# A change to a kernel

A Trainium2 kernel in raw Bass. Each change is traced through the code before it is run; then its result is given, and at the end why.

## The inputs

From the reference program:

~~~python
kernel_name = 'mk_seq_postln_d1_jaxref_r8_4de9b0'
~~~

The reference program's inputs, by name, type and shape:

~~~text
L0_attn_x: float32 [8, 512, 128]
L0_attn_w_qkv: float32 [3072, 128]
L0_attn_w_out: float32 [128, 1024]
L0_attn_b_out: float32 [128]
L0_attn_ln_g: float32 [64]
L0_attn_ln_b: float32 [64]
L0_attn_w1: float32 [16, 64]
L0_attn_b1: float32 [16]
L0_attn_w2: float32 [1, 16]
L0_attn_b2: float32 [1]
L0_ffn_g1: float32 [128]
L0_ffn_Wq: float32 [128, 128]
L0_ffn_Wdkv: float32 [128, 64]
L0_ffn_Wuk: float32 [64, 128]
L0_ffn_Wuv: float32 [64, 128]
L0_ffn_Wo: float32 [128, 128]
L0_ffn_g2: float32 [128]
L0_ffn_gate_w: float32 [128, 8]
L0_ffn_w1: float32 [8, 128, 256]
L0_ffn_w2: float32 [8, 256, 128]
~~~

## The kernel

This version passes the check below. Parts that the changes do not touch are left out, as marked.

~~~python
from contextlib import ExitStack
import numpy as np
import concourse.bass as bass
from concourse import mybir
ALU = mybir.AluOpType
ACT = mybir.ActivationFunctionType
AX = mybir.AxisListType.X
F32 = mybir.dt.float32
F32R = mybir.dt.float32r
BF16 = mybir.dt.bfloat16
NEG_MAX = float(np.finfo(np.float32).min)
ds = bass.ds
B, T, D = 8, 512, 128
P = 128
C = T // P
NC = B * C
H, DH = 16, 64
INNER = H * DH
NI = INNER // P
TOPK = 32
HB = P // TOPK
NH = B // HB
GH = 16
GR0 = 32
LN_EPS = 1e-5
RMS_EPS = 1e-6
MH, MD = 16, 8
LAT = 64
NG = MH // 4
R = 32
SHIFT = 3 * MD
NE, EH = 8, 256
# ... lines 33 to 35 left out
        self.eng, self.sem, self.n, self.base = eng, sem, 0, 0
# ... lines 37 to 40 left out
def head_at(k):
    return 2 * (k % (H // 2)) + k // (H // 2)
def gated_attention(nc, keep, x, xT, wqkvT, woutT, b_out, ln_g, ln_b, w1gT, b1g, w2gT, b2g):
    X, ident, SR, delta = keep["X"], keep["ident"], keep["SR"], keep["delta"]
    ctx = ExitStack()
    with ctx:
        def sb(name, shape, dt=F32):
# ... lines 48 to 56 stand in the diff
        wmean = sb("wmean", [P, 2])
        Wc = sb("Wc", [P, DH])
        w1raw = sb("w1raw", [P, 64])
# ... lines 60 to 70 left out
        selb = sb("selb", [B, B, P])
# ... lines 72 to 98 stand in the diff
        bank = [ctx.enter_context(nc.psum_tensor(f"a{i}", [P, 512], F32)) for i in range(8)]
        ld_gate, ld_zero, ld_x, ld_w = sem("ld_gate"), sem("ld_zero"), sem("ld_x"), sem("ld_w")
        ld_xT = [sem(f"ld_xT{j}") for j in range(4)]
        ld_wq = sem("ld_wq")
        zeroed, consts = sem("zeroed"), sem("consts")
        wc_ready, cb_ps = sem("wc_ready"), sem("cb_ps")
        f_ps, f_sb, g_ps, g_used, std_ready, hpre, gelu, sc_ps = (
# ... lines 106 to 116 stand in the diff
        block = ctx.enter_context(nc.Block())
        @block.sync
        def _(sp):
            sp.dma_start(WQKV[:, 0:INNER], wqkvT[:, 0:INNER]).then_inc(ld_wq, 16)
            sp.dma_start(gcol[0:DH, :], ln_g).then_inc(ld_gate, 16)
            sp.dma_start(gcol[DH:P, :], ln_g).then_inc(ld_gate, 16)
# ... lines 123 to 142 left out
        def _(pool):
# ... lines 144 to 150 left out
            own(pool.memset(w2sel[:, :, :], 0.0))
# ... lines 152 to 158 stand in the diff
            own(pool.memset(ones64[DH:P, GR0:GR0 + GH], 1.0 / DH))
            own(pool.affine_select(out=ident[:, :], in_=ident[:, :], compare_op=ALU.not_equal, fill=1.0, base=0,
                               pattern=[[-1, P]], channel_multiplier=1))
            own(pool.affine_select(out=selb[:, :, :], in_=selb[:, :, :], compare_op=ALU.not_equal, fill=1.0, base=0,
                               pattern=[[-1, B], [0, P]], channel_multiplier=1))
            own(pool.affine_select(out=selh[:, :, :], in_=selh[:, :, :], compare_op=ALU.is_ge, fill=0.0, base=0,
                                   pattern=[[1, NH * P]], channel_multiplier=-TOPK))
            own(pool.affine_select(out=selh[:, :, :], in_=selh[:, :, :], compare_op=ALU.is_ge, fill=0.0,
                               base=TOPK - 1, pattern=[[-1, NH * P]], channel_multiplier=TOPK))
            own(pool.iota(iota32[:, :], pattern=[[1, TOPK]], base=0, channel_multiplier=0,
                      allow_small_or_imprecise_dtypes=True))
# ... lines 170 to 178 stand in the diff
            own(pool.affine_select(out=keep["identb"][:, :], in_=keep["identb"][:, :], compare_op=ALU.not_equal,
                               fill=1.0, base=0, pattern=[[-1, P]], channel_multiplier=1))
            for at in (0, T - P):
                tri = keep["maskb"][:, at:at + P]
# ... lines 183 to 199 stand in the diff
                                       base_all[:, b, :].unsqueeze(1).broadcast_to([P, C, D]), ALU.add))
        @block.tensor
        def _(pe):
            mm = nc.tensor.matmul
# ... lines 204 to 245 left out
            pe.wait_ge(ld_x, 16)
            pe.wait_ge(gr_ready, 1)
            pe.wait_ge(w1_scaled, 1)
            for b in range(B):
                o = (2 * TOPK + 1) * (b % HB)
# ... lines 251 to 319 stand in the diff
            own = Chain(act, act_own)
            for j in range(B // 2):
# ... lines 322 to 324 left out
                A(Fc[:, j % 2, :], bank[j % 2][:, :], ACT.Copy).then_inc(f_sb, 1)
# ... lines 326 to 338 left out
            A(wqkv[:, D:3 * D], bank[5][:, 0:2 * D], ACT.Identity, scale=g1c[:, :]).then_inc(w1_scaled, 1)
            own(A(wqkv[:, 0:D], wqkv[:, 0:D], ACT.Identity, scale=g1c[:, :]))
            own(A(w1raw, w1raw, ACT.Identity, scale=g2c[:, :]))
            A(keep["w1h"][:, :, :], w1raw, ACT.Copy).then_inc(w1_high, 1)
# ... lines 343 to 378 stand in the diff
            own = Chain(dve, dve_own)
# ... lines 380 to 427 left out
            V_.memset(GR[:, :, 2 * TOPK:], 1.0 / T).then_inc(gr_ready, 1)
            dve.wait_ge(sr_ps, 1)
# ... lines 430 to 536 stand in the diff
        upto = 2 * NE if e == NE - 2 else min(2 * NE, 2 * e + 3)
        units += [("hidden", k) for k in range(sum(u[0] == "hidden" for u in units), upto)] + [("down", e)]
    slots = range(UNIT_FROM, UNIT_FROM + SLOTS)
    placed = []
    for slot, (what, n) in zip(slots, units):
# ... lines 542 to 548 left out
def order_of_trip(b):
    units = expert_units()
    steps = []
# ... lines 552 to 555 left out
        for at, what, n in units:
# ... lines 557 to 559 left out
        for kc, at in enumerate(VALUE_AT):
# ... lines 561 to 567 left out
        for kc, at in enumerate(SELECT_AT):
# ... lines 569 to 572 left out
    for slot in range(SLOTS):
# ... lines 574 to 585 left out
        for after, what, k in AT.get(slot, []):
            put(what, b + after, k)
        steps += START.get((b, slot), [])
        experts(slot, ("hidden", "down"))
    return steps
# ... lines 591 to 597 stand in the diff
        def sb(name, shape, dt=F32):
            return ctx.enter_context(nc.sbuf_tensor(name, shape, dt))
# ... lines 600 to 607 stand in the diff
        qT2 = sb("qT2", [P, 2, T], F32R)
# ... lines 609 to 611 left out
        oT = sb("oT", [P, NG, T])
# ... lines 613 to 623 stand in the diff
        lg, lgx, ex = sb("lg", [P, C, NE]), sb("lgx", [P, C, NE]), sb("ex", [P, C, NE])
        before, equal = sb("before", [P, C, NE, NE]), sb("equal", [P, C, NE, NE])
# ... lines 626 to 643 stand in the diff
        trips = [order_of_trip(b) for b in range(-2, B + 2)]
        order = [step for steps in trips for step in steps]
        in_turn = [step for step in order if step[0] in IN_TURN]
        bank_of = {step: (i % BANKS, i // BANKS) for i, step in enumerate(in_turn)}
        def bank(*step):
            return turns[bank_of[step][0]]
        def is_full(*step):
            return full[bank_of[step][0]]
        def is_free(*step):
            return free[bank_of[step][0]]
        def wait_full(eng, *step):
            eng.wait_ge(is_full(*step), bank_of[step][1] + 1)
        def wait_free(eng, *step):
            eng.wait_ge(is_free(*step), bank_of[step][1] + 1)
# ... lines 658 to 663 left out
        def _(sp):
            for b in range(B):
                sp.wait_ge(s["out_ready"], b + 1)
                sp.dma_start(out_v[:, C * b:C * b + C, :], outb[:, :, :]).then_inc(s["out_done"], 16)
            sp.wait_ge(s["out_done"], 16 * B)
        @block.gpsimd
        def _(pool):
            own = Chain(pool, s["own_pool"])
# ... lines 672 to 690 stand in the diff
                    wait(pool, "pv_done", C * (NG * (b - 1) + n + 1))
                    pool.tensor_copy(va[:, :, 4 * n:4 * n + 4, 0:MD],
                                     vstage[:, b % 2, :, 4 * MD * n:4 * MD * n + 4 * MD].rearrange(
                                         "p c (h m) -> p c h m", m=MD)).then_inc(s["v_placed"], 1)
# ... lines 695 to 697 left out
                    pool.tensor_tensor(r2[:, :], me2[:, :], mhalf[:, 0:C], ALU.pow).then_inc(s["r2_ready"], 1)
# ... lines 699 to 725 left out
                    pool.tensor_tensor(rs3[:, :], ve3[:, :], mhalf[:, 0:C], ALU.pow).then_inc(s["rs3_ready"], 1)
        @block.tensor
        def _(pe):
            mm, tr = nc.tensor.matmul, nc.tensor.transpose
            for step in order:
                what, b, n = step
                if what in IN_TURN:
                    into = bank(*step)
                    if bank_of[step][1]:
                        pe.wait_ge(is_free(*step), bank_of[step][1])
# ... lines 736 to 744 stand in the diff
                    for c in range(C):
                        last = tr(into[:, P * c:P * c + P], xr[:, c, :], ident[:, :])
                    last.then_inc(is_full(*step), 1)
# ... lines 748 to 867 left out
        def _(act):
            A = nc.scalar.activation
            for what, b, n in order:
                u = NG * b + n
                if what in ("nextT", "attnT", "tokensT", "keys", "queries", "again"):
                    wait_full(act, what, b, n)
                    src = bank(what, b, n)
                if what == "normalize":
# ... lines 876 to 883 stand in the diff
                    wait_full(act, "qkv", b, n)
                    src = bank("qkv", b, n)
# ... lines 886 to 948 left out
        def _(dve):
            V = nc.vector
            own = Chain(dve, s["own_dve"])
            for what, b, n in order:
# ... lines 953 to 963 left out
                    V.tensor_tensor(xb, xb, bank("apply", b, 0)[:, :].rearrange("p (c d) -> p c d", d=D),
                                    ALU.add).then_inc(is_free("apply", b, 0), 1)
                elif what == "deviations":
# ... lines 967 to 969 left out
                    last.then_inc(s["st1_ready"], 1)
                elif what == "variances":
                    dve.wait_ge(s["st1_ready"], b + 1)
# ... lines 973 to 989 stand in the diff
                    cs, p = SCORES[i]
                    dve.wait_ge(s["s_ps"], SCORE_STEPS * u + i + 1)
# ... lines 992 to 1021 left out
                    V.tensor_copy(lg[:, :, :], bank("logits", b, 0)[:, 0:C * NE].rearrange("p (c e) -> p c e", e=NE)
                                  ).then_inc(is_free("logits", b, 0), 1)
# ... lines 1024 to 1054 left out
                elif what == "sum":
                    if n == 0:
                        dve.wait_ge(s["comb_ready"], b + 1)
                    wait(dve, "prod_used", NE * b + n - 1)
                    wait_full(dve, "down", b, n)
                    V.tensor_tensor(prod[:, n % 2, :, :], bank("down", b, n)[:, :].rearrange("p (c d) -> p c d", d=D),
                                    comb[:, :, n:n + 1].broadcast_to([P, C, D]), ALU.mult).then_inc(is_free("down", b, n), 1)
                elif what == "norm":
# ... lines 1063 to 1069 stand in the diff
                    V.tensor_scalar(ve3[:, :], mv3[:, :, 1], LN_EPS, None, ALU.add).then_inc(s["ve3_ready"], 1)
                elif what == "result":
                    dve.wait_ge(s["rs3_ready"], b + 1)
# ... lines 1073 to 1076 left out
def program(nc, ins, out):
    with ExitStack() as ctx:
        def sb(name, shape, dt=F32):
            return ctx.enter_context(nc.sbuf_tensor(name, shape, dt))
        keep = {
            "X": sb("X", [P, NC, D]),
            "qs": sb("qs", [P, 2, C, MH, R], F32R),
            "ks": sb("ks", [P, 2, C, MH, R], F32R),
            "ident": sb("ident", [P, P]),
            "identb": sb("identb", [P, P], BF16),
            "maskb": sb("maskb", [P, T], BF16),
            "tri": sb("tri", [P, NE, NE]),
            "SR": sb("SR", [P, NH, T]),
            "delta": sb("delta", [P, NH, D]),
            "va": sb("va", [P, C, MH, R]),
            "w1h": sb("w1h", [P, NE, EH], F32R),
            "w1l": sb("w1l", [P, NE, EH], F32R),
# ... lines 1094 to 1105 stand in the diff
                         (keep["g2c"][:, :], ins["g2"]), (keep["wgate"][:, :], ins["gate_w"]),
# ... lines 1107 to 1147 left out
~~~

## The check

Each version is built for the chip and then run in the instruction-level simulator with its race detector on. The run must end, and the outputs must be finite and agree with the reference within bounds. A version can fail by a data race, a semaphore race, a deadlock, NaN or inf, wrong values, a read of memory that it has not written, or a refusal by the build. The simulator fills memory that was never written with NaN and refuses most reads of bytes that still belong to an earlier tile.

## Change 1, to the kernel above

~~~diff
--- before.py
+++ after.py
@@ -48,9 +48,10 @@
             return ctx.enter_context(nc.sbuf_tensor(name, shape, dt))
         def sem(name):
             return ctx.enter_context(nc.semaphore(name))
+        idle_q, idle_k = (keep[n][:, :, :, :, :].bitcast(F32).rearrange("p a c h r -> p (a c h r)") for n in ("qs", "ks"))
         XT = sb("XT", [P, B * T])
         WQKV = sb("WQKV", [P, 3 * INNER])
-        WOUT = sb("WOUT", [P, NI, D])
+        WOUT, V1 = keep["WOUT"], keep["V1"]
         room = sb("room", [P, 8, T])
         Fc, sq, var, hid = (room[:, 2 * i:2 * i + 2, :] for i in range(4))
         wsum = sb("wsum", [P, DH])
@@ -72,27 +73,21 @@
         selh = sb("selh", [B, NH, P])
         rcol = sb("rcol", [P, 1])
         iota32 = sb("iota32", [P, TOPK])
-        scores = sb("scores", [B, T])
-        cur = sb("cur", [B, 2, T])
+        scores, gv, ones512, mask, pos, slot = (idle_q[0:B, T * i:T * i + T] for i in range(6))
+        cur = idle_q[0:B, 6 * T:8 * T].rearrange("b (i t) -> b i t", i=2)
         top8 = sb("top8", [B, 8])
-        gv = sb("gv", [B, T])
-        ones512 = sb("ones512", [B, T])
-        mask = sb("mask", [B, T])
-        pos = sb("pos", [B, T])
-        slot = sb("slot", [B, T])
         slotT = sb("slotT", [P, B, C])
         gT = sb("gT", [P, B, C])
-        GR = sb("GR", [P, NC, 2 * TOPK + 1])
+        GR = idle_k[:, 0:NC * (2 * TOPK + 1)].rearrange("p (i k) -> p i k", i=NC)
         Xg = sb("Xg", [P, B * TOPK])
         Xc = sb("Xc", [P, B * TOPK])
         xm = sb("xm", [P, B])
-        QK = XT[:, :].rearrange("p (i t) -> p i t", t=B * TOPK)
-        V = sb("V", [P, NH, INNER])
-        S0 = Fc.rearrange("p n (h t) -> p n h t", t=TOPK)
-        mx = sb("mx", [P, NH, 6, H])
-        BD = sb("BD", [P, H, P])
+        QK = [XT[:, 0:2 * NI * P].rearrange("p (i t) -> p i t", t=P), keep["QK1"]]
+        V = [sb("V0", [P, INNER]), V1]
+        S0 = room[:, 0, :].rearrange("p (h t) -> p h t", t=TOPK)
+        OT = room[:, 2:4, :].rearrange("p k (q t) -> p (k q) t", t=P)
         BDT = room[:, 4:8, :].rearrange("p k (q t) -> p (k q) t", t=P)
-        OT = sq.rearrange("p k (q t) -> p (k q) t", t=P)
+        mx = sb("mx", [P, 5, H])
         vmT = sb("vmT", [P, NI, B])
         base = sb("base", [B, D])
         base_all = sb("base_all", [P, B, D])
@@ -106,11 +101,11 @@
             sem(n) for n in ("f_ps", "f_sb", "g_ps", "g_used", "std_ready", "hpre", "gelu", "sc_ps"))
         sc_sb, sig, slot_ready, slotT_ps, slotT_sb, sr_ps, sr_sb, gr_ready = (
             sem(n) for n in ("sc_sb", "sig", "slot_ready", "slotT_ps", "slotT_sb", "sr_ps", "sr_sb", "gr_ready"))
+        qk1_sb, bdT_zero = sem("qk1_sb"), sem("bdT_zero")
         xs_ps, xs_sb, qk_ps, q_sb, k_sb, v_ps, v_sb, vm_ps, vm_sb, base_ps, base_sb = (
             sem(n) for n in ("xs_ps", "xs_sb", "qk_ps", "q_sb", "k_sb", "v_ps", "v_sb", "vm_ps", "vm_sb", "base_ps", "base_sb"))
-        s_ps, s_sb, s_shift, s_exp, em, bd_ready, bdT_ps, bdT_sb, o_ps, o_sb, dl_ps, dl_sb = (
-            sem(n) for n in ("s_ps", "s_sb", "s_shift", "s_exp", "em", "bd_ready", "bdT_ps", "bdT_sb", "o_ps", "o_sb",
-                             "dl_ps", "dl_sb"))
+        s_ps, m_ready, s_shift, s_exp, em, bdT_ready, o_ps, o_sb, dl_ps, all_sb = (
+            sem(n) for n in ("s_ps", "m_ready", "s_shift", "s_exp", "em", "bdT_ready", "o_ps", "o_sb", "dl_ps", "all_sb"))
         ld_next = sem("ld_next")
         wqk_ps, w1_scaled, w1_high = sem("wqk_ps"), sem("w1_scaled"), sem("w1_high")
         dve_own, pool_own, act_own = sem("dve_own"), sem("pool_own"), sem("act_own")
@@ -152,7 +147,7 @@
             own(pool.memset(selb[:, :, :], 0.0))
             own(pool.memset(selh[:, :, :], 1.0))
             own(pool.memset(ones8[:, :], 1.0))
-            own(pool.memset(ones512[:, :], 1.0))
+            own(pool.memset(ones512, 1.0))
             own(pool.memset(keep["mhalf"][:, :], -0.5))
             own(pool.memset(keep["tri"][:, :, :], 1.0))
             own(pool.memset(ones64[0:DH, 0:GH], 1.0 / DH))
@@ -170,9 +165,8 @@
             for a in range(HB):
                 own(pool.iota(rcol[TOPK * a:TOPK * (a + 1), :], pattern=[[0, 1]], base=0, channel_multiplier=1,
                           allow_small_or_imprecise_dtypes=True))
-            own(pool.affine_select(out=keep["tri"][:, :, :], in_=keep["tri"][:, :, :], compare_op=ALU.is_gt, fill=0.0,
-                               base=0, pattern=[[1, NE], [-1, NE]], channel_multiplier=0))
-            pool.memset(BD[:, :, :], 0.0).then_inc(consts, 1)
+            pool.affine_select(out=keep["tri"][:, :, :], in_=keep["tri"][:, :, :], compare_op=ALU.is_gt, fill=0.0,
+                               base=0, pattern=[[1, NE], [-1, NE]], channel_multiplier=0).then_inc(consts, 1)
             pool.wait_ge(consts, 1)
             own(pool.memset(keep["identb"][:, :], 0.0))
             own(pool.memset(keep["maskb"][:, :], 0.0))
@@ -183,17 +177,21 @@
                 own(pool.affine_select(out=tri, in_=tri, compare_op=ALU.is_ge, fill=BIG, base=0, pattern=[[-1, P]],
                                        channel_multiplier=1))
             pool.wait_ge(wc_ready, 2)
-            own(pool.memset(keep["qs"][:, :, :, :, :].bitcast(F32), 0.0))
-            own(pool.memset(keep["ks"][:, :, :, :, :].bitcast(F32), 0.0))
-            own(pool.memset(keep["ks"][:, :, :, :, SHIFT:SHIFT + 2].bitcast(F32), 1.0))
-            pool.wait_ge(gr_ready, 1)
             own(pool.memset(keep["va"][:, :, :, :], 0.0))
             own(pool.memset(keep["va"][:, :, :, MD:MD + 1], 1.0))
+            own(pool.memset(keep["BDT1"], 0.0))
+            pool.wait_ge(gr_ready, 1)
+            pool.memset(BDT, 0.0).then_inc(bdT_zero, 1)
+            pool.wait_ge(bdT_zero, 1)
+            pool.wait_ge(sr_sb, 1)
+            own(pool.memset(keep["qs"][:, :, :, :, :].bitcast(F32), 0.0))
             pool.wait_ge(w1_high, 1)
             own(pool.tensor_tensor(keep["w1l"][:, :, :], keep["w1raw"], keep["w1h"][:, :, :].bitcast(F32),
                                    ALU.subtract))
-            pool.wait_ge(ld_x, 16)
-            pool.wait_ge(base_sb, 2)
+            pool.wait_ge(xs_ps, NH)
+            own(pool.memset(keep["ks"][:, :, :, :, :].bitcast(F32), 0.0))
+            own(pool.memset(keep["ks"][:, :, :, :, SHIFT:SHIFT + 2].bitcast(F32), 1.0))
+            pool.wait_ge(all_sb, 2)
             for b in range(B):
                 ts = slice(C * b, C * b + C)
                 own(pool.tensor_tensor(X[:, ts, :], X[:, ts, :],
@@ -251,69 +249,66 @@
                 for c in range(C):
                     last = mm(bank[4 + b // HB][:, o:o + 2 * TOPK + 1], X[:, C * b + c, :], GR[:, C * b + c, :],
                               start=(c == 0), stop=(c == C - 1))
-            last.then_inc(xs_ps, 1)
+                if b % HB == HB - 1:
+                    last.then_inc(xs_ps, 1)
+            def queries_keys(n, banks):
+                for g in range(4):
+                    for k in range(4):
+                        at = P * (4 * g + k)
+                        last = mm(banks[g][:, P * k:P * k + P], WQKV[:, at:at + P], Xg[:, P * n:P * n + P],
+                                  start=True, stop=True)
+                    last.then_inc(qk_ps, 1)
+            def values(n, banks):
+                for k in range(2):
+                    mm(banks[k][:, :], Xc[:, P * n:P * n + P],
+                       WQKV[:, 2 * INNER + 512 * k:2 * INNER + 512 * k + 512], start=True, stop=True).then_inc(v_ps, 1)
             pe.wait_ge(xs_sb, 1)
             pe.wait_ge(ld_w, 48)
             pe.wait_ge(sr_sb, 1)
-            for i in range(NI):
-                if i >= 4:
-                    pe.wait_ge(q_sb, i - 3)
-                for k in range(2):
-                    n = 2 * i + k
-                    last = mm(bank[i % 4][:, 256 * k:256 * k + 256], WQKV[:, P * n:P * n + P], Xg[:, :],
-                              start=True, stop=True)
-                last.then_inc(qk_ps, 1)
-            for n in range(NH):
-                for k in range(2):
-                    if n == 1:
-                        pe.wait_ge(v_sb, k + 1)
-                    mm(bank[6 + k][:, :], Xc[:, P * n:P * n + P],
-                       WQKV[:, 2 * INNER + 512 * k:2 * INNER + 512 * k + 512], start=True, stop=True).then_inc(v_ps, 1)
+            queries_keys(0, bank[0:4])
+            pe.wait_ge(xs_sb, 2)
             for i in range(NI):
                 last = mm(bank[4][:, B * i:B * i + B], WQKV[:, 2 * INNER + P * i:2 * INNER + P * i + P], xm[:, :],
                           start=True, stop=True)
             last.then_inc(vm_ps, 1)
+            values(0, bank[6:8])
+            pe.wait_ge(q_sb, 2)
+            pe.wait_ge(k_sb, 2)
+            for odd in range(2):
+                rows = slice(DH * odd, DH * odd + DH)
+                for i in range(NI):
+                    for a in range(HB):
+                        at = slice(TOPK * a, TOPK * a + TOPK)
+                        last = mm(bank[odd][at, TOPK * i:TOPK * i + TOPK], QK[0][rows, i, at], QK[0][rows, NI + i, at],
+                                  start=True, stop=True, tile_position=(DH * odd, TOPK * a))
+                last.then_inc(s_ps, 1)
             pe.wait_ge(vm_sb, 1)
             for i in range(NI):
                 mm(bank[5][0:B, 0:D], vmT[:, i, :], WOUT[:, i, :], start=(i == 0), stop=False)
             mm(bank[5][0:B, 0:D], ones8[:, :], bout[:, :], start=False, stop=True).then_inc(base_ps, 1)
+            pe.wait_ge(v_sb, 2)
+            queries_keys(1, [bank[k] for k in (2, 3, 6, 7)])
             pe.wait_ge(base_sb, 1)
             for b in range(B):
                 last = mm(bank[4 + b // 4][:, D * (b % 4):D * (b % 4) + D], selb[:, b, :], base[:, :],
                           start=True, stop=True)
             last.then_inc(base_ps, 1)
-            pe.wait_ge(q_sb, NI // 2)
-            pe.wait_ge(k_sb, NI // 2)
-            pe.wait_ge(v_sb, 4)
-            pe.wait_ge(base_sb, 2)
-            for n in range(NH):
-                for q in range(4):
-                    for k in range(4):
-                        h = head_at(4 * q + k)
-                        rows = slice(DH * (h % 2), DH * (h % 2) + DH)
-                        last = mm(bank[4 * n + q][:, P * k:P * k + P], QK[rows, h // 2, P * n:P * n + P],
-                                  QK[rows, NI + h // 2, P * n:P * n + P], start=True, stop=True)
-                last.then_inc(s_ps, 1)
-            for n in range(NH):
-                pe.wait_ge(bd_ready, n + 1)
-                for q in range(4):
-                    for k in range(4):
-                        last = nc.tensor.transpose(bank[4 * n + q][:, P * k:P * k + P], BD[:, 4 * q + k, :],
-                                                   ident[:, :])
-                    last.then_inc(bdT_ps, 1)
-                pe.wait_ge(bdT_sb, 4 * n + 4)
-                for k in range(H):
-                    h = head_at(k)
-                    i = h // 2
-                    rows = slice(DH * (h % 2), DH * (h % 2) + DH)
-                    last = mm(bank[4 * n + i // 4][rows, P * (i % 4):P * (i % 4) + P], V[:, n, DH * h:DH * h + DH],
-                              BDT[:, k, :], start=True, stop=True)
-                last.then_inc(o_ps, 1)
-                pe.wait_ge(o_sb, 2 * n + 2)
-                for i in range(NI):
-                    last = mm(bank[4 * n + 2][:, 0:D], OT[:, i, :], WOUT[:, i, :], start=(i == 0),
-                              stop=(i == NI - 1))
-                last.then_inc(dl_ps, 1)
+            pe.wait_ge(qk1_sb, 2)
+            values(1, bank[2:4])
+            pe.wait_ge(bdT_ready, 1)
+            pe.wait_ge(all_sb, 2)
+            for k in range(H):
+                h = head_at(k)
+                i = h // 2
+                rows = slice(DH * (h % 2), DH * (h % 2) + DH)
+                last = mm(bank[4 + i // 4][rows, P * (i % 4):P * (i % 4) + P], V[0][:, DH * h:DH * h + DH],
+                          BDT[:, k, :], start=True, stop=True)
+            last.then_inc(o_ps, 1)
+            pe.wait_ge(o_sb, 2)
+            pe.wait_ge(qk1_sb, 4)
+            for i in range(NI):
+                last = mm(bank[6][:, 0:D], OT[:, i, :], WOUT[:, i, :], start=(i == 0), stop=(i == NI - 1))
+            last.then_inc(dl_ps, 1)
         @block.scalar
         def _(act):
             A = nc.scalar.activation
@@ -343,36 +338,36 @@
             A(wqkv[:, 0:D], wqkv[:, 0:D], ACT.Copy, scale=MD ** -0.5)
             A(wgate[:, :], wgate[:, :], ACT.Identity, scale=g2c[:, :])
             A(wexp2[:, :, :, :], wexp2[:, :, :, :], ACT.Copy, scale=0.5)
-            act.wait_ge(xs_ps, 1)
-            for i in range(NI // 2, NI):
-                act.wait_ge(qk_ps, i + 1)
-                A(QK[:, 2 * i:2 * i + 2, :], bank[i % 4][:, :].rearrange("p (k t) -> p k t", k=2),
+            for g in range(2, 4):
+                act.wait_ge(qk_ps, g + 1)
+                A(QK[0][:, 4 * g:4 * g + 4, :], bank[g][:, :].rearrange("p (k t) -> p k t", k=4),
                   ACT.Copy).then_inc(k_sb, 1)
-            for n in range(NH):
-                for k in range(2):
-                    act.wait_ge(v_ps, 2 * n + k + 1)
-                    A(V[:, n, 512 * k:512 * k + 512], bank[6 + k][:, :], ACT.Copy).then_inc(v_sb, 1)
-            def exponentials(n):
-                act.wait_ge(s_shift, 2 * n + 1)
-                A(mx[:, n, 1, :], mx[:, n, 0, :], ACT.Exp, scale=-1.0).then_inc(em, 1)
-                act.wait_ge(s_shift, 2 * n + 2)
-                A(S0[:, n, :, :], S0[:, n, :, :], ACT.Exp).then_inc(s_exp, 1)
-            exponentials(0)
-            for n in range(NH):
-                for q in range(4):
-                    act.wait_ge(bdT_ps, 4 * n + q + 1)
-                    if n and q == 0:
-                        act.wait_ge(o_ps, 1)
-                    A(BDT[:, 4 * q:4 * q + 4, :], bank[4 * n + q][:, :].rearrange("p (k t) -> p k t", k=4),
-                      ACT.Copy).then_inc(bdT_sb, 1)
-                if n == 0:
-                    exponentials(1)
-                act.wait_ge(o_ps, n + 1)
-                if n:
-                    act.wait_ge(dl_ps, 1)
-                for i in range(2):
-                    A(OT[:, 4 * i:4 * i + 4, :], bank[4 * n + i][:, :].rearrange("p (k t) -> p k t", k=4),
-                      ACT.Copy).then_inc(o_sb, 1)
+            for k in range(2):
+                act.wait_ge(v_ps, k + 1)
+                A(V[0][:, 512 * k:512 * k + 512], bank[6 + k][:, :], ACT.Copy).then_inc(v_sb, 1)
+            def other_half(g, of):
+                act.wait_ge(qk_ps, 4 + g + 1)
+                A(QK[1][:, 4 * g:4 * g + 4, :], of[:, :].rearrange("p (k t) -> p k t", k=4), ACT.Copy,
+                  scale=DH ** -0.5 if g < 2 else 1.0).then_inc(qk1_sb, 1)
+            act.wait_ge(m_ready, 1)
+            A(mx[:, 1, :], mx[:, 0, :], ACT.Exp, scale=-1.0).then_inc(em, 1)
+            act.wait_ge(s_shift, 1)
+            A(S0, S0, ACT.Exp).then_inc(s_exp, 1)
+            other_half(0, bank[2])
+            other_half(1, bank[3])
+            other_half(2, bank[6])
+            act.wait_ge(base_ps, 2)
+            for n in range(2):
+                A(base_all[:, 4 * n:4 * n + 4, :], bank[4 + n][:, :].rearrange("p (b d) -> p b d", b=4),
+                  ACT.Copy).then_inc(all_sb, 1)
+            other_half(3, bank[7])
+            for k in range(2):
+                act.wait_ge(v_ps, 2 + k + 1)
+                A(V[1][:, 512 * k:512 * k + 512], bank[2 + k][:, :], ACT.Copy).then_inc(v_sb, 1)
+            act.wait_ge(o_ps, 1)
+            for i in range(2):
+                A(OT[:, 4 * i:4 * i + 4, :], bank[4 + i][:, :].rearrange("p (k t) -> p k t", k=4),
+                  ACT.Copy).then_inc(o_sb, 1)
         @block.vector
         def _(dve):
             V_ = nc.vector
@@ -430,107 +425,107 @@
             for n in range(NH):
                 last = V_.tensor_scalar(SR[:, n, :], bank[2 + n][:, :], rcol[:, :], None, ALU.is_equal)
             last.then_inc(sr_sb, 1)
-            dve.wait_ge(xs_ps, 1)
             for n in range(NH):
+                dve.wait_ge(xs_ps, n + 1)
                 v = bank[4 + n][:, 0:HB * (2 * TOPK + 1)].rearrange("p (b k) -> p b k", b=HB)
                 o = slice(P * n, P * n + P)
                 V_.tensor_copy(Xg[:, o].rearrange("p (b k) -> p b k", b=HB), v[:, :, 0:TOPK])
                 V_.tensor_copy(Xc[:, o].rearrange("p (b k) -> p b k", b=HB), v[:, :, TOPK:2 * TOPK])
-                last = V_.tensor_copy(xm[:, HB * n:HB * n + HB], v[:, :, 2 * TOPK])
-            last.then_inc(xs_sb, 1)
-            for i in range(NI // 2):
-                dve.wait_ge(qk_ps, i + 1)
-                V_.tensor_scalar(QK[:, 2 * i:2 * i + 2, :], bank[i % 4][:, :].rearrange("p (k t) -> p k t", k=2),
+                V_.tensor_copy(xm[:, HB * n:HB * n + HB], v[:, :, 2 * TOPK]).then_inc(xs_sb, 1)
+            for g in range(2):
+                dve.wait_ge(qk_ps, g + 1)
+                V_.tensor_scalar(QK[0][:, 4 * g:4 * g + 4, :], bank[g][:, :].rearrange("p (k t) -> p k t", k=4),
                                  DH ** -0.5, None, ALU.mult).then_inc(q_sb, 1)
             dve.wait_ge(vm_ps, 1)
             V_.tensor_copy(vmT[:, :, :], bank[4][:, 0:NI * B].rearrange("p (i b) -> p i b", b=B)).then_inc(vm_sb, 1)
+            m, e_, total, r, u = (mx[:, k, :] for k in range(5))
+            for odd in range(2):
+                heads = slice(NI * odd, NI * odd + NI)
+                src = bank[odd][:, 0:NI * TOPK].rearrange("p (k t) -> p k t", t=TOPK)
+                dve.wait_ge(s_ps, odd + 1)
+                last = V_.tensor_reduce(m[:, heads], src, AX, ALU.max)
+            own(last)
+            V_.tensor_scalar(m, m, 0.0, None, ALU.max).then_inc(m_ready, 1)
+            dve.wait_ge(m_ready, 1)
+            for odd in range(2):
+                heads = slice(NI * odd, NI * odd + NI)
+                src = bank[odd][:, 0:NI * TOPK].rearrange("p (k t) -> p k t", t=TOPK)
+                last = V_.tensor_tensor(S0[:, heads, :], src, m[:, heads].unsqueeze(2).broadcast_to([P, NI, TOPK]),
+                                        ALU.subtract)
+            last.then_inc(s_shift, 1)
             dve.wait_ge(base_ps, 1)
             V_.tensor_copy(base[:, :], bank[5][0:B, 0:D]).then_inc(base_sb, 1)
-            dve.wait_ge(base_ps, 2)
-            for n in range(2):
-                last = V_.tensor_copy(base_all[:, 4 * n:4 * n + 4, :],
-                                      bank[4 + n][:, :].rearrange("p (b d) -> p b d", b=4))
-            last.then_inc(base_sb, 1)
-            for n in range(NH):
-                m, e_, s, r, u, _ = (mx[:, n, k, :] for k in range(6))
-                dve.wait_ge(s_ps, n + 1)
-                for q in range(4):
-                    for a in range(HB):
-                        rows = slice(TOPK * a, TOPK * a + TOPK)
-                        last = V_.tensor_copy(S0[rows, n, 4 * q:4 * q + 4, :],
-                                              bank[4 * n + q][rows, :].rearrange("p (k t) -> p k t", k=4)[:, :, rows])
-                own(last)
-                own(V_.tensor_reduce(m, S0[:, n, :, :], AX, ALU.max))
-                V_.tensor_scalar(m, m, 0.0, None, ALU.max).then_inc(s_shift, 1)
-                dve.wait_ge(s_shift, 2 * n + 1)
-                V_.tensor_tensor(S0[:, n, :, :], S0[:, n, :, :], m.unsqueeze(2).broadcast_to([P, H, TOPK]),
-                                 ALU.subtract).then_inc(s_shift, 1)
-                dve.wait_ge(em, n + 1)
-                dve.wait_ge(s_exp, n + 1)
-                own(V_.tensor_reduce(s, S0[:, n, :, :], AX, ALU.add))
-                own(V_.scalar_tensor_tensor(out=s, in0=e_, scalar=float(T - TOPK), in1=s, op0=ALU.mult, op1=ALU.add))
-                own(V_.reciprocal(r, s))
-                V_.tensor_tensor(u, e_, r, ALU.mult)
-                own(V_.tensor_tensor(S0[:, n, :, :], S0[:, n, :, :], r.unsqueeze(2).broadcast_to([P, H, TOPK]),
-                                     ALU.mult))
-                if n:
-                    dve.wait_ge(bdT_ps, 4)
-                for a in range(HB):
-                    rows = slice(TOPK * a, TOPK * a + TOPK)
-                    last = V_.tensor_tensor(BD[rows, :, rows], S0[rows, n, :, :],
-                                            u[rows].unsqueeze(2).broadcast_to([TOPK, H, TOPK]), ALU.subtract)
-                last.then_inc(bd_ready, 1)
-            for n in range(NH):
-                dve.wait_ge(dl_ps, n + 1)
-                V_.tensor_copy(delta[:, n, :], bank[4 * n + 2][:, 0:D]).then_inc(dl_sb, 1)
+            dve.wait_ge(em, 1)
+            dve.wait_ge(s_exp, 1)
+            own(V_.tensor_reduce(total, S0, AX, ALU.add))
+            V_.tensor_tensor(S0, S0, e_.unsqueeze(2).broadcast_to([P, H, TOPK]), ALU.subtract)
+            own(V_.scalar_tensor_tensor(out=total, in0=e_, scalar=float(T - TOPK), in1=total, op0=ALU.mult,
+                                        op1=ALU.add))
+            own(V_.reciprocal(r, total))
+            own(V_.tensor_tensor(S0, S0, r.unsqueeze(2).broadcast_to([P, H, TOPK]), ALU.mult))
+            dve.wait_ge(bdT_zero, 1)
+            for a in range(HB):
+                rows = slice(TOPK * a, TOPK * a + TOPK)
+                last = V_.transpose(BDT[rows, :, rows], S0[rows, :, :])
+            last.then_inc(bdT_ready, 1)
+            dve.wait_ge(dl_ps, 1)
+            V_.tensor_copy(delta[:, 0, :], bank[6][:, 0:D])
 SCORES = [(cs, p) for cs in ((0, 1), (2,), (3,)) for p in (0, 1)]
 WEIGHTS = [(kcs, p) for kcs in ((0,), (1,), (2, 3)) for p in (1, 0)]
 SCORE_STEPS, WEIGHT_STEPS = len(SCORES), len(WEIGHTS)
 SLOTS = NG * WEIGHT_STEPS
-AHEAD = 9
+AHEAD = 12
 HALF = T // 2
 SELECT_AT = (2, 4, 6, 6)
 VALUE_AT = (3, 5, 6, 7)
 ADD_LAG = 2
 UNIT_FROM = 12
-IN_TURN = ("apply", "turn", "attnT", "project", "tokensT", "logits", "again", "keys", "queries", "nextT", "qkv", "hidden",
+IN_TURN = ("apply", "half scores", "half outputs", "half delta", "turn", "attnT", "project", "tokensT", "logits", "again", "keys", "queries", "nextT", "qkv", "hidden",
            "down")
 BANKS = 3
 AT = {
+    0: [(0, "shift", 1)],
+    1: [(0, "again", 1)],
     2: [(-1, "turn", 0)],
-    3: [(-1, "turn", 1), (0, "values", 3), (0, "shift", 1)],
-    4: [(-1, "turn", 2), (0, "again", 1)],
-    5: [(-1, "turn", 3)],
-    6: [(-1, "attnT", 0)],
-    7: [(-1, "project", 0), (-1, "statistics", 0), (0, "keys", 3)],
-    8: [(-1, "moments", 0), (-1, "root", 0), (0, "queries", 3)],
-    9: [(1, "values", 0), (-1, "scale", 0), (-1, "residuals", 0), (0, "shift", 2)],
-    10: [(-1, "tokensT", 0), (-1, "split", 0), (0, "again", 2)],
+    3: [(-1, "turn", 1), (0, "values", 3)],
+    4: [(-1, "turn", 2), (0, "keys", 3)],
+    5: [(-1, "turn", 3), (0, "queries", 3)],
+    6: [(-1, "attnT", 0), (0, "shift", 2)],
+    7: [(-1, "project", 0), (-1, "statistics", 0), (0, "again", 2)],
+    8: [(-1, "moments", 0), (-1, "root", 0)],
+    9: [(1, "values", 0), (-1, "scale", 0), (-1, "residuals", 0), (1, "keys", 0)],
+    10: [(-1, "tokensT", 0), (-1, "split", 0), (1, "queries", 0)],
     11: [(-1, "logits", 0), (-1, "rank", 0)],
-    12: [(-1, "compare", 0), (1, "keys", 0)],
-    13: [(-1, "count", 0), (-1, "combine", 0), (1, "queries", 0), (2, "next", 0)],
+    12: [(0, "shift", 3), (-1, "compare", 0)],
+    13: [(0, "again", 3), (-1, "count", 0), (-1, "combine", 0), (2, "next", 0)],
     14: [(-2, "norm", 0), (-2, "norm root", 0)],
-    15: [(1, "values", 1), (2, "nextT", 0), (-2, "result", 0), (0, "shift", 3)],
-    16: [(0, "again", 3)],
-    18: [(2, "qkv", 0), (2, "parts", 0)],
-    19: [(1, "keys", 1), (2, "qkv", 1), (2, "parts", 1)],
-    20: [(1, "queries", 1), (2, "qkv", 2), (2, "parts", 2)],
-    21: [(1, "values", 2), (2, "qkv", 3), (2, "parts", 3), (1, "shift", 0)],
-    22: [(1, "again", 0)],
+    15: [(1, "values", 1), (2, "nextT", 0), (-2, "result", 0)],
+    16: [(1, "keys", 1)],
+    17: [(1, "queries", 1)],
+    18: [(1, "shift", 0), (2, "qkv", 0), (2, "parts", 0)],
+    19: [(1, "again", 0), (2, "qkv", 1), (2, "parts", 1)],
+    20: [(2, "qkv", 2), (2, "parts", 2)],
+    21: [(1, "values", 2), (2, "qkv", 3), (2, "parts", 3)],
+    22: [(1, "keys", 2)],
+    23: [(1, "queries", 2)],
 }
-AT[1] = [(0, "keys", 2)]
-AT[2].append((0, "queries", 2))
 START = {}
 LATER = {2: (0, 1), 3: (0, 12), 4: (1, 1), 5: (2, 1), 6: (3, 1), 7: (4, 1)}
+OTHER_HALF = {(0, 4): [("half scores", 0)], (0, 5): [("half scores", 1)], (0, 6): [("half exponentials", 0)],
+              (0, 7): [("half sums", 0)], (0, 8): [("half weights", 0)], (0, 9): [("half turned", 0)],
+              (0, 10): [("half turned", 1)], (0, 16): [("half outputs", 0)], (0, 17): [("half outputs", 1)],
+              (0, 18): [("half delta", 0)]}
 def layer_norm(b, apply, deviations, variances, offset):
     for at, steps in ((apply, ["apply"]), (deviations, ["deviations"]), (variances, ["variances", "first root"]),
-                      (offset, ["offset", "normalize", "scale root"])):
+                      (offset, ["offset", "normalize"])):
         START.setdefault(at, []).extend((what, b, 0) for what in steps)
 layer_norm(0, (-2, 8), (-2, 8), (-2, 8), (-2, 10))
 layer_norm(1, (-2, 9), (-2, 9), (-2, 9), (-1, 11))
 for b in range(2, B):
     trip, slot = LATER[b]
     layer_norm(b, *((trip, slot + i) for i in range(4)))
+for at, steps in OTHER_HALF.items():
+    START.setdefault(at, []).extend((what, 0, n) for what, n in steps)
 def expert_units():
     units = []
     for e in range(NE):
@@ -591,7 +586,8 @@
 def causal_attention_and_experts(nc, keep, out):
     X, ident, identb, maskb = keep["X"], keep["ident"], keep["identb"], keep["maskb"]
     qs, ks, mhalf, tri, SR, delta = (keep[n] for n in ("qs", "ks", "mhalf", "tri", "SR", "delta"))
-    wqkv, wo, va, hid = (keep[n] for n in ("wqkv", "wo", "va", "hid"))
+    wqkv, wo, va, late = (keep[n] for n in ("wqkv", "wo", "va", "late"))
+    WOUT, QK1, V1, S1, BDT1, OT1 = (keep[n] for n in ("WOUT", "QK1", "V1", "S1", "BDT1", "OT1"))
     w1h, w1l, wexp2, wgate = (keep[n] for n in ("w1h", "w1l", "wexp2", "wgate"))
     ctx = ExitStack()
     with ctx:
@@ -600,8 +596,8 @@
         def sem(name):
             return ctx.enter_context(nc.semaphore(name))
         st1, mv1 = sb("st1", [P, C, 6]), sb("mv1", [P, 2, C, 2])
-        ve1, rs1, off1 = sb("ve1", [P, 2, C]), sb("rs1", [P, 2, C]), sb("off1", [P, 2, C])
-        sq1, me1, r1 = sb("sq1", [P, 2, C]), sb("me1", [P, 2, C]), sb("r1", [P, 2, C])
+        ve1, rs1 = sb("ve1", [P, 2, 2, C]), sb("rs1", [P, 2, 2, C])
+        rv1, off1 = sb("rv1", [P, 2, C]), sb("off1", [P, 2, C])
         xr = sb("xr", [P, C, D])
         xrT = sb("xrT", [P, T])
         qT = sb("qT", [P, 2, T], F32R)
@@ -613,11 +609,15 @@
         rden = sb("rden", [P, C, MH])
         attn = sb("attn", [P, C, D])
         attnT = sb("attnT", [P, T])
-        x2 = sb("x2", [P, C, D])
-        prod = sb("prod", [P, 2, C, D])
-        t = sb("t", [P, C, D])
-        tT = sb("tT", [P, T])
-        junk, ms2, r2 = sb("junk", [P, C, D]), sb("ms2", [P, C]), sb("r2", [P, C])
+        hid = late[:, 0:4, :].rearrange("p (a k) t -> p a k t", a=2)
+        tanh = late[:, 4:6, :]
+        prod = late[:, 6:8, :].rearrange("p a (c d) -> p a c d", d=D)
+        junk = late[:, 8, :].rearrange("p (c d) -> p c d", d=D)
+        acc = late[:, 9:11, :].rearrange("p a (c d) -> p a c d", d=D)
+        x2, t, outb = (late[:, k, :].rearrange("p (c d) -> p c d", d=D) for k in (11, 12, 14))
+        tT = late[:, 13, :]
+        mh = sb("mh", [P, 5, H])
+        ms2, r2 = sb("ms2", [P, C]), sb("r2", [P, C])
         me2 = sb("me2", [P, C])
         st3, mv3, ve3, rs3 = sb("st3", [P, C, 6]), sb("mv3", [P, C, 2]), sb("ve3", [P, C]), sb("rs3", [P, C])
         off3 = sb("off3", [P, C])
@@ -626,18 +626,15 @@
         rank, top1 = sb("rank", [P, C, NE]), sb("top1", [P, C])
         wsum, wrec = sb("wsum2", [P, C]), sb("wrec", [P, C])
         comb = sb("comb", [P, C, NE])
-        tanh = sb("tanh", [P, 2, T])
         vstage = sb("vstage", [P, 2, C, D])
         tTh, tTl = sb("tTh", [P, T], F32R), sb("tTl", [P, T], F32R)
-        acc = sb("acc", [P, 2, C, D])
-        outb = sb("outb", [P, C, D])
         psS = ctx.enter_context(nc.psum_tensor("psS", [P, 2, 512], F32))
         psW = ctx.enter_context(nc.psum_tensor("psW", [P, 2, 512], F32))
         psV = ctx.enter_context(nc.psum_tensor("psV", [P, 512], F32))
         turns = [ctx.enter_context(nc.psum_tensor(f"turn{k}", [P, 512], F32)) for k in range(BANKS)]
-        names = """st1_ready ve1_ready rs1_ready off1_ready x_ready me1_ready r1_ready xr_ready v_placed s_ps max_ready
+        names = """st1_ready ve1_ready rs1_ready off1_ready x_ready half_em half_exp half_T xr_ready v_placed s_ps max_ready
             shift_ready st_ps exp_ready masked pv_done oT_sb high_ready prod_used both_ready ms2_ready
-            r2_ready t_ready tT_split lg_shift lg_exp comb_ready tanh_ready ve3_ready rs3_ready off3_ready
+            r2_ready t_ready tT_split lg_shift lg_exp comb_ready tanh_ready st3_ready ve3_ready rs3_ready off3_ready
             out_ready out_done own_pool own_dve""".split()
         s = {n: sem(n) for n in names}
         full, free = [sem(f"full{k}") for k in range(BANKS)], [sem(f"free{k}") for k in range(BANKS)]
@@ -672,19 +669,16 @@
             for what, b, n in order:
                 if what == "first root":
                     pool.wait_ge(s["ve1_ready"], b + 1)
-                    pool.tensor_tensor(rs1[:, b % 2, :], ve1[:, b % 2, :], mhalf[:, 0:C],
+                    pool.tensor_tensor(rs1[:, b % 2, :, :].rearrange("p k c -> p (k c)"),
+                                       ve1[:, b % 2, :, :].rearrange("p k c -> p (k c)"), mhalf[:, :],
                                        ALU.pow).then_inc(s["rs1_ready"], 1)
-                elif what == "scale root":
-                    pool.wait_ge(s["me1_ready"], b + 1)
-                    pool.tensor_tensor(r1[:, b % 2, :], me1[:, b % 2, :], mhalf[:, 0:C],
-                                       ALU.pow).then_inc(s["r1_ready"], 1)
                 elif what == "next":
                     pool.wait_ge(s["x_ready"], b + 1)
-                    pool.wait_ge(s["r1_ready"], b + 1)
+                    pool.wait_ge(s["rs1_ready"], b + 1)
                     if b:
                         wait_full(pool, "nextT", b - 1, 0)
                     pool.tensor_tensor(xr[:, :, :], X[:, C * b:C * b + C, :],
-                                       r1[:, b % 2, :].unsqueeze(2).broadcast_to([P, C, D]),
+                                       rs1[:, b % 2, 1, :].unsqueeze(2).broadcast_to([P, C, D]),
                                        ALU.mult).then_inc(s["xr_ready"], 1)
                 elif what == "values":
                     wait_free(pool, "qkv", b, C - 1)
@@ -736,9 +730,34 @@
                 if what == "apply":
                     i, a = divmod(b, HB)
                     rows = slice(TOPK * a, TOPK * a + TOPK)
+                    if i:
+                        wait_free(pe, "half delta", 0, 0)
                     for c in range(C):
                         last = mm(into[:, D * c:D * c + D], SR[rows, i, P * c:P * c + P], delta[rows, i, :],
                                   start=True, stop=True, tile_position=(TOPK * a, 0))
+                    last.then_inc(is_full(*step), 1)
+                elif what == "half scores":
+                    rows = slice(DH * n, DH * n + DH)
+                    for i in range(NI):
+                        for a in range(HB):
+                            at = slice(TOPK * a, TOPK * a + TOPK)
+                            last = mm(into[at, TOPK * i:TOPK * i + TOPK], QK1[rows, i, at], QK1[rows, NI + i, at],
+                                      start=True, stop=True, tile_position=(DH * n, TOPK * a))
+                    last.then_inc(is_full(*step), 1)
+                elif what == "half outputs":
+                    pe.wait_ge(s["half_T"], 2)
+                    for k in range(H):
+                        h = head_at(k)
+                        i, rows = h // 2 - 4 * n, slice(DH * (h % 2), DH * (h % 2) + DH)
+                        if 0 <= i < 4:
+                            last = mm(into[rows, P * i:P * i + P], V1[:, DH * h:DH * h + DH], BDT1[:, k, :],
+                                      start=True, stop=True)
+                    last.then_inc(is_full(*step), 1)
+                elif what == "half delta":
+                    for i in range(2):
+                        wait_free(pe, "half outputs", 0, i)
+                    for i in range(NI):
+                        last = mm(into[:, 0:D], OT1[:, i, :], WOUT[:, i, :], start=(i == 0), stop=(i == NI - 1))
                     last.then_inc(is_full(*step), 1)
                 elif what == "nextT":
                     pe.wait_ge(s["xr_ready"], b + 1)
@@ -876,8 +895,17 @@
                     act.wait_ge(s["off1_ready"], b + 1)
                     for c in range(C):
                         last = A(X[:, C * b + c, :], X[:, C * b + c, :], ACT.Identity, bias=off1[:, b % 2, c:c + 1],
-                                 scale=rs1[:, b % 2, c:c + 1])
+                                 scale=rs1[:, b % 2, 0, c:c + 1])
                     last.then_inc(s["x_ready"], 1)
+                elif what == "half exponentials":
+                    for i in range(2):
+                        wait_free(act, "half scores", 0, i)
+                    A(mh[:, 1, :], mh[:, 0, :], ACT.Exp, scale=-1.0).then_inc(s["half_em"], 1)
+                    A(S1, S1, ACT.Exp).then_inc(s["half_exp"], 1)
+                elif what == "half outputs":
+                    wait_full(act, "half outputs", 0, n)
+                    A(OT1[:, 4 * n:4 * n + 4, :], bank("half outputs", 0, n)[:, :].rearrange("p (k t) -> p k t", k=4),
+                      ACT.Copy).then_inc(is_free("half outputs", 0, n), 1)
                 elif what == "nextT":
                     A(xrT[:, :], src[:, :], ACT.Copy).then_inc(is_free(what, b, n), 1)
                 elif what == "parts":
@@ -973,17 +1001,42 @@
                     for c in range(C):
                         last = V.bn_aggr(mv1[:, b % 2, c, :], st1[:, c, :])
                     own(last)
-                    V.tensor_scalar(ve1[:, b % 2, :], mv1[:, b % 2, :, 1], LN_EPS, None,
+                    own(V.tensor_scalar(ve1[:, b % 2, 0, :], mv1[:, b % 2, :, 1], LN_EPS, None, ALU.add))
+                    own(V.reciprocal(rv1[:, b % 2, :], ve1[:, b % 2, 0, :]))
+                    own(V.tensor_tensor(rv1[:, b % 2, :], rv1[:, b % 2, :], mv1[:, b % 2, :, 1], ALU.mult))
+                    V.tensor_scalar(ve1[:, b % 2, 1, :], rv1[:, b % 2, :], RMS_EPS, None,
                                     ALU.add).then_inc(s["ve1_ready"], 1)
                 elif what == "offset":
                     dve.wait_ge(s["rs1_ready"], b + 1)
                     V.scalar_tensor_tensor(out=off1[:, b % 2, :], in0=mv1[:, b % 2, :, 0], scalar=-1.0,
-                                           in1=rs1[:, b % 2, :], op0=ALU.mult,
+                                           in1=rs1[:, b % 2, 0, :], op0=ALU.mult,
                                            op1=ALU.mult).then_inc(s["off1_ready"], 1)
-                    own(V.tensor_tensor(sq1[:, b % 2, :], rs1[:, b % 2, :], rs1[:, b % 2, :], ALU.mult))
-                    own(V.tensor_tensor(sq1[:, b % 2, :], sq1[:, b % 2, :], mv1[:, b % 2, :, 1], ALU.mult))
-                    V.tensor_scalar(me1[:, b % 2, :], sq1[:, b % 2, :], RMS_EPS, None,
-                                    ALU.add).then_inc(s["me1_ready"], 1)
+                elif what == "half scores":
+                    heads = slice(NI * n, NI * n + NI)
+                    src = bank("half scores", 0, n)[:, 0:NI * TOPK].rearrange("p (k t) -> p k t", t=TOPK)
+                    wait_full(dve, "half scores", 0, n)
+                    own(V.tensor_reduce(mh[:, 0, heads], src, AX, ALU.max))
+                    own(V.tensor_scalar(mh[:, 0, heads], mh[:, 0, heads], 0.0, None, ALU.max))
+                    V.tensor_tensor(S1[:, heads, :], src, mh[:, 0, heads].unsqueeze(2).broadcast_to([P, NI, TOPK]),
+                                    ALU.subtract).then_inc(is_free("half scores", 0, n), 1)
+                elif what == "half sums":
+                    dve.wait_ge(s["half_em"], 1)
+                    dve.wait_ge(s["half_exp"], 1)
+                    own(V.tensor_reduce(mh[:, 2, :], S1, AX, ALU.add))
+                    V.tensor_tensor(S1, S1, mh[:, 1, :].unsqueeze(2).broadcast_to([P, H, TOPK]), ALU.subtract)
+                    own(V.scalar_tensor_tensor(out=mh[:, 2, :], in0=mh[:, 1, :], scalar=float(T - TOPK), in1=mh[:, 2, :],
+                                               op0=ALU.mult, op1=ALU.add))
+                    own(V.reciprocal(mh[:, 3, :], mh[:, 2, :]))
+                elif what == "half weights":
+                    own(V.tensor_tensor(S1, S1, mh[:, 3, :].unsqueeze(2).broadcast_to([P, H, TOPK]), ALU.mult))
+                elif what == "half turned":
+                    for a in (2 * n, 2 * n + 1):
+                        rows = slice(TOPK * a, TOPK * a + TOPK)
+                        last = V.transpose(BDT1[rows, :, rows], S1[rows, :, :])
+                    last.then_inc(s["half_T"], 1)
+                elif what == "half delta":
+                    wait_full(dve, "half delta", 0, 0)
+                    V.tensor_copy(delta[:, 1, :], bank("half delta", 0, 0)[:, 0:D]).then_inc(is_free("half delta", 0, 0), 1)
                 elif what == "maximum":
                     g, i = divmod(n, SCORE_STEPS)
                     u = NG * b + g
@@ -1063,7 +1116,9 @@
                     dve.wait_ge(s["prod_used"], NE * b + NE)
                     for c in range(C):
                         last = V.bn_stats(st3[:, c, :], acc[:, b % 2, c, :])
-                    own(last)
+                    last.then_inc(s["st3_ready"], 1)
+                elif what == "norm root":
+                    dve.wait_ge(s["st3_ready"], b + 1)
                     for c in range(C):
                         last = V.bn_aggr(mv3[:, c, :], st3[:, c, :])
                     own(last)
@@ -1094,12 +1149,19 @@
             "wexp2": sb("wexp2", [P, NE, 2, D]),
             "wgate": sb("wgate", [P, NE]),
             "g2c": sb("g2c", [P, 1]),
-            "hid": sb("hid2", [P, 2, 2, T]),
-            "mhalf": sb("mhalf", [P, NC]),
+            "QK1": sb("QK1", [P, 2 * NI, P]),
+            "mhalf": sb("mhalf", [P, 2 * C]),
         }
         keep.update(wqkv=sb("wqkv", [P, 3 * D]), wo=sb("wo", [P, D]), wd=sb("wd", [LAT, D]),
                     wu=sb("wu", [LAT, 2, D]), g1c=sb("g1c", [P, 1]))
-        keep["w1raw"] = keep["hid"][:, :, :, :].rearrange("p a k t -> p (a k t)").rearrange("p (e h) -> p e h", e=NE)
+        late = sb("late", [P, 15, T])
+        keep["late"] = late
+        keep["w1raw"] = late[:, 0:4, :].rearrange("p k t -> p (k t)").rearrange("p (e h) -> p e h", e=NE)
+        keep["BDT1"] = late[:, 4:8, :].rearrange("p k (q t) -> p (k q) t", t=P)
+        keep["S1"] = late[:, 8, :].rearrange("p (h t) -> p h t", t=TOPK)
+        keep["OT1"] = late[:, 9:11, :].rearrange("p k (q t) -> p (k q) t", t=P)
+        keep["V1"] = late[:, 11:13, :].rearrange("p k t -> p (k t)")
+        keep["WOUT"] = late[:, 13:15, :].rearrange("p k (q d) -> p (k q) d", d=D)
         keep["loads"] = [(keep["wd"][:, :], ins["WdkvT"]), (keep["wu"][:, 0, :], ins["Wuk"]),
                          (keep["wu"][:, 1, :], ins["Wuv"]), (keep["g1c"][:, :], ins["g1"]),
                          (keep["wqkv"][:, 0:D], ins["Wq"]), (keep["wo"][:, :], ins["Wo"]),
~~~

### Trace

1. Diff in order.
 - Setup: `idle_q`, `idle_k` view `qs`, `ks` as F32. `WOUT`, `V1`, `QK1`, `BDT1`, `S1`, `OT1` move to `keep`. `scores` to `slot`, `cur` and `GR` become views; `BD` goes.
 - Semaphores: `qk1_sb`, `bdT_zero`, `m_ready`, `bdT_ready`, `all_sb`.
 - GpSimd: clears of `qs`, `ks` are reordered, and those of `BDT`, `BDT1` are added.
 - First block: PE, ACT and DVE finish half 0 and only project half 1.
 - Constants: `AHEAD` 9 to 12, `AT` shifted, `OTHER_HALF` added.
 - Second block: views into `late`, new LN1 root, "half ..." steps, `norm` split.
 - `keep`: `late` [P,15,T], `mhalf` [P,8].

2. Do the views fit? `qs` holds 2·4·16·32 = 4096 elements; six rows of 512 plus `cur` 6T:8T end at 4096. `GR` needs 32·65 = 2080 of `ks`'s 4096. Both fit.

3. Are these views cleared too early? The `qs` memset follows `pool.wait_ge(gr_ready, 1)` and `pool.wait_ge(sr_sb, 1)`. DVE gives `sr_sb` after `sr_ps`, which lies behind the gate's selection and the PE broadcast. `ks` is cleared after `pool.wait_ge(xs_ps, NH)`; `last.then_inc(xs_ps, 1)` fires at b=3 and b=7, so 2 means every `GR` read is done. That PE stream waited on `ld_x`, which also covers the removed pool wait on X. Closed.

4. `BDT` is room 4:8, the gate's `var` and `hid`. The memset waits `gr_ready`, downstream of the scores made from `hid`. DVE writes the diagonal only after `dve.wait_ge(bdT_zero, 1)`. `BDT1` is late 4:8 and `w1raw` late 0:4, so the clear misses `w1raw`.

5. PSUM in the first block, by hand.
 - Bank 4 holds b=0..3 and bank 5 b=4..7. DVE reads bank 4 at `xs_ps`≥1 while PE writes bank 5; different banks.
 - Half 0 projection uses banks 0..3 (`qk_ps` 1..4); DVE empties 0,1 (`q_sb` 2), ACT empties 2,3 (`k_sb` 2). The vm sums enter bank 4 after `xs_sb`≥2.
 - Scores enter 0,1 after `q_sb` 2 and `k_sb` 2. Half 1 enters 2,3,6,7 after `v_sb` 2.
 - Base broadcasts enter 4,5 after `vm_sb` and `base_sb` 1. `values(1, bank[2:4])` follows `qk1_sb` 2.
 - Outputs enter 4,5 after `all_sb` 2. Delta enters 6 after `qk1_sb` 4, and ACT's read of 6 is the third increment. Every reuse has its reader's wait.

6. Could two row tiles meet in one bank? `odd` selects both the row tile `DH * odd` and the bank `bank[odd]`. Within one bank only the four column tiles 0,32,64,96 vary, with rows fixed at 64. The Trainium skill (PSUM) says different column tiles may share a bank and different row tiles may not. The second block's `half scores` has n=0 and n=1 as consecutive in-turn steps, hence different banks of three. Closed.

7. Values. `head_at(k)` for k=0..7 gives 0,2,..14, so head `i` even is k=i; k=8..15 gives odd heads. Scores of `odd` land at heads 8·odd..8·odd+7, matching. Old weights were S·r − e·r; new are (S−e)·r, the same. The sum is reduced before the subtraction, with `own`. The unchained subtraction is followed by chained DVE instructions before S0 is read again. The skill's VectorE page names one intervening DVE op as sufficient against the stale read; here two chained ones intervene.

8. Does `V_.transpose(BDT[rows, :, rows], S0[rows, :, :])` turn the right blocks? Input is 32 partitions by 16 groups of 32; each group is one 32×32 block. The output walks the same 16 groups, landing in columns `rows`. The skill states DVE transposes 32×32 blocks SBUF to SBUF, and both are SBUF. This replaces BD and the PE transpose; off-diagonals are the zeros of step 4. Whether the builder takes the strided 3-D form is not shown.

9. Deadlock in the first block? ACT reaches `m_ready` after `v_ps` 2; DVE needs `s_ps`, which needs only `q_sb` and `k_sb`. ACT then gives `em`, `s_exp`; DVE has sent `base_sb` before waiting on them. PE then sends `base_ps` 2, ACT `all_sb`, `qk1_sb` 4. `bdT_zero` needs nothing later than `gr_ready`. No cycle.

10. Second block aliases. `half turned` ends at trip 0 slot 10, outputs at 16 and 17, delta at 18. Batch 0's `statistics` (late 11) is trip 1 slot 7, `moments` (late 8) slot 8, `residuals` slot 9, `tokensT` (late 13) slot 10. Expert units (late 4:8) start at slot 12 or later. PE program order puts half outputs and delta before `project` and `tokensT`, whose full waits gate later writers. S1's last DVE read precedes `half_T`, PE waits for 2, and ACT waits for half outputs. These accesses are ordered.

11. `free` and `full` turns: half scores are freed by DVE, half outputs by ACT, half delta by DVE, once each. ACT waits both scores before reading `mh`. `apply` with i=1 first occurs for b=4 at (1,1), after (0,18). PE waits half delta's free, so `delta[:, 1]` exists.

12. LN1: me = var/(var+eps)+RMS_EPS equals the old rs²·var+RMS_EPS. The pow takes 8 values, `mhalf` 8. Is `rs1[:, b % 2]` overwritten early? Root 2 is at (0,3), while `next` 0 at (-2,13) waited `x_ready` 1. Root 3 at (0,14) follows `next` 1 at (-1,13). Root 4 at (1,3) follows `next` 2 at (0,13), which waited `x_ready` 3. Ordered after the reads that `x_ready` covers.

13. `norm root` on DVE waits `st3_ready` b+1, given by `norm` in the same slot, then feeds `ve3_ready`; no inversion.

14. `AHEAD` +3: keys 12,19,1,7 become 9,16,22,4; queries 13,20,2,8 become 10,17,23,5; shift 21,3,9,15 become 18,0,6,12; again 22,4,10,16 become 19,1,7,13. All move by three slots alike. The lines placing scores are left out, so whether the buffers' depth permits 12 is undecided.

15. Space: the first block loses more than `late` adds. The second gains 8 KiB for `QK1`, as `late`'s 30 KiB replaces 8 + 22. The total cannot be formed.

16. The printed lines give no fault. The riskiest new access is ACT and DVE reuse of `late` over half 1's operands, closed by PE's `half_T` wait and later full-bank waits. Residual risk is the strided DVE transpose, the unseen depth behind `AHEAD`, and space. The forecast is a pass.

Verdict before the run: it passes the check (chance of passing: 69 in 100).

### Result

The version passed the check. It also gave the right result on a Trainium2 chip.

## Why change 1 passed

A near version failed with a data race:

~~~text
RaceCondition: Single-core race (core 0)
WRITE(room) without proper synchronization with prior op WRITE(room) which is Pool instruction #38, but this WRITE is only synchronized with Pool instructions through #29.
Prior Instruction I-166 :  PL Memset wait:S[gr_ready]>=1 out=[dt.float32@room_set+2048:[[4096, 128], [1, 2048]]] mode=Const constant=0  update:S[pool_own]++1
Current Instruction I-621 : DVE StreamTranspose wait:S[dve_own]>=23 out=[dt.float32@room_set+2048:[[4096, 32], [128, 16], [1, 32]]] in=[dt.float32@room_set:[[4096, 32], [1, 512]]] 
~~~

From that version to this one:

~~~diff
--- before.py
+++ after.py
@@ -102,5 +102,5 @@
         sc_sb, sig, slot_ready, slotT_ps, slotT_sb, sr_ps, sr_sb, gr_ready = (
             sem(n) for n in ("sc_sb", "sig", "slot_ready", "slotT_ps", "slotT_sb", "sr_ps", "sr_sb", "gr_ready"))
-        qk1_sb = sem("qk1_sb")
+        qk1_sb, bdT_zero = sem("qk1_sb"), sem("bdT_zero")
         xs_ps, xs_sb, qk_ps, q_sb, k_sb, v_ps, v_sb, vm_ps, vm_sb, base_ps, base_sb = (
             sem(n) for n in ("xs_ps", "xs_sb", "qk_ps", "q_sb", "k_sb", "v_ps", "v_sb", "vm_ps", "vm_sb", "base_ps", "base_sb"))
@@ -182,5 +182,6 @@
             own(pool.memset(keep["BDT1"], 0.0))
             pool.wait_ge(gr_ready, 1)
-            own(pool.memset(BDT, 0.0))
+            pool.memset(BDT, 0.0).then_inc(bdT_zero, 1)
+            pool.wait_ge(bdT_zero, 1)
             pool.wait_ge(sr_sb, 1)
             own(pool.memset(keep["qs"][:, :, :, :, :].bitcast(F32), 0.0))
@@ -463,4 +464,5 @@
             own(V_.reciprocal(r, total))
             own(V_.tensor_tensor(S0, S0, r.unsqueeze(2).broadcast_to([P, H, TOPK]), ALU.mult))
+            dve.wait_ge(bdT_zero, 1)
             for a in range(HB):
                 rows = slice(TOPK * a, TOPK * a + TOPK)
~~~

The easiest place to break is the transposed weight matrix `BDT`. Pool clears all of it and DVE then writes only the diagonal blocks with `V_.transpose(BDT[rows, :, rows], S0[rows, :, :])`. These are two writers on two engines, over the same bytes of `room`.

In this version the clear signals `pool.memset(BDT, 0.0).then_inc(bdT_zero, 1)`, and DVE executes `dve.wait_ge(bdT_zero, 1)` before the first transpose. PE reads `BDT` after `bdT_ready`, so it inherits both writes.

The near version had `own(pool.memset(BDT, 0.0))` and no DVE wait. The message names that pair: the Memset I-166, Pool instruction #38, and the StreamTranspose I-621. Both start at `room_set+2048`, which is element 4·512, where `BDT` begins. DVE was synchronized with Pool only through #29. The transpose waited on `dve_own`, which orders DVE's own work, while the clear raised `pool_own`. The clear's wait on `gr_ready` orders it after DVE's earlier work, not before the transpose.

The deciding rule is in the message: a write needs synchronization with the prior write. The skill's overview also says that the engines run in parallel and synchronize only through semaphores. A late clear could zero finished weights on a chip; that is not run.

The trace in hindsight. Step 4 decided it: it names the clear, the diagonal writes and `dve.wait_ge(bdT_zero, 1)`.

Step 6 is false in "consecutive in-turn steps": `half scores` 0 is in slot 4 and `half scores` 1 in slot 5, and `queries` 3, also in `IN_TURN`, stands in slot 5 ahead of it. With that one step between, the two still get different banks of three.

Step 7 is loose in "head `i` even is k=i": by its own list, head 2i is at k=i.

Step 10 is incomplete in "Expert units (late 4:8)": `hid` uses late 0:4 too, and the step does not name `acc` over `OT1` (late 9:11) or `outb` over `WOUT` (late 14).

Step 3, on the gate's path to `sr_ps`, and step 10, on where the expert units are placed, lean on left-out lines. The result settles the doubts about space, the strided transpose and the depth behind `AHEAD`.

To carry over. When a PE transpose from a pre-cleared source is replaced by DVE block transposes into a buffer that Pool clears, check that DVE's transposes are ordered after that very clear. A chain on `pool_own` or `dve_own` orders only its own engine.
